# A change to a kernel

A Trainium2 kernel in Tile. Each change is traced through the code before it is run; then its result is given, and at the end why.

## The inputs

From the reference program:

~~~python
kernel_name = 'mk_adj_preln_d1_adj_256_f98fdc'
def setup_inputs(seed: int = 0):
    np.random.seed(seed)
    _w = jnp.asarray
    def _rec_inputs():
        import jax
        import jax.numpy as jnp
        _gk = jax.random.key(seed)
        x = -0.0005207 + 1.001 * jax.random.normal(jax.random.fold_in(_gk, 1), (3327, 256), jnp.float32)
        _a = jax.random.bernoulli(jax.random.fold_in(_gk, 2), 0.00120228, (3327, 3327))
        _a = jnp.logical_or(_a, jnp.eye(3327, dtype=bool))
        _af = _a.astype(jnp.float32)
        _af = _af * jax.random.uniform(jax.random.fold_in(_gk, 3), (3327, 3327), jnp.float32, 0.05, 1)
        adj = _af
        return x, adj
    x, adj = _rec_inputs()
    def _L0_gnn_setup():
        import jax, jax.numpy as jnp
        import numpy as np
        D_IN = 256
        D_ATTN = 64
        STEPS = 2
        TOP_P = 0.9
        TAU = 1.0
        LN_EPS = 1e-05
        N_NODES = 8192
        def _top_p_attention(X, W1, W2, W3):
            q = X @ W1.T @ W2.T
            k = X @ W3.T
            logits = q @ k.T / TAU
            probs = jax.nn.softmax(logits, axis=-1)
            idx = jnp.argsort(-probs, axis=-1)
            sp = jnp.take_along_axis(probs, idx, axis=-1)
            cs = jnp.cumsum(sp, axis=-1)
            keep_sorted = cs - sp < TOP_P
            rows = jnp.arange(probs.shape[0])[:, None]
            mask = jnp.zeros(probs.shape, dtype=bool).at[rows, idx].set(keep_sorted)
            A = probs * mask
            return A / jnp.maximum(A.sum(-1, keepdims=True), 1e-12)
        key = jax.random.key(seed)
        ks = jax.random.split(key, 8)
        N, d, da, steps = (N_NODES, D_IN, D_ATTN, STEPS)
        X = jax.random.normal(ks[0], (N, d), dtype=jnp.float32)
        S = jax.random.uniform(ks[1], (N, N), dtype=jnp.float32)
        W1 = jax.random.normal(ks[2], (da, d), dtype=jnp.float32) / np.sqrt(d)
        W2 = jax.random.normal(ks[3], (da, da), dtype=jnp.float32) / np.sqrt(da)
        W3 = jax.random.normal(ks[4], (da, d), dtype=jnp.float32) / np.sqrt(d)
        U1 = jax.random.normal(ks[5], (steps, d, d), dtype=jnp.float32) / np.sqrt(d)
        U2 = jax.random.normal(ks[6], (steps, d, d), dtype=jnp.float32) / np.sqrt(d)
        ln_g = jnp.ones((d,), dtype=jnp.float32)
        ln_b = jnp.zeros((d,), dtype=jnp.float32)
        return {'X': X, 'S': S, 'W1': W1, 'W2': W2, 'W3': W3, 'U1': U1, 'U2': U2, 'ln_g': ln_g, 'ln_b': ln_b}
    _L0_gnn_all = _L0_gnn_setup()
    _L0_gnn_in = {k: v for k, v in _L0_gnn_all.items() if k in ('W1', 'W2', 'W3', 'U1', 'U2', 'ln_g', 'ln_b', )}
    del _L0_gnn_all
    return {
        "x": x,
        "adj": adj,
        "L0_gnn_W1": _L0_gnn_in["W1"],
        "L0_gnn_W2": _L0_gnn_in["W2"],
        "L0_gnn_W3": _L0_gnn_in["W3"],
        "L0_gnn_U1": _L0_gnn_in["U1"],
        "L0_gnn_U2": _L0_gnn_in["U2"],
        "L0_gnn_ln_g": _L0_gnn_in["ln_g"],
        "L0_gnn_ln_b": _L0_gnn_in["ln_b"],
    }
~~~

## The kernel

This version passes the check below. Parts that the changes do not touch are left out, as marked.

~~~python
import math
from contextlib import ExitStack
import concourse.bass as bass
import concourse.tile as tile
from concourse import mybir
from concourse.masks import make_identity
from concourse._compat import with_exitstack
F32 = mybir.dt.float32
I32 = mybir.dt.int32
I16 = mybir.dt.int16
U8 = mybir.dt.uint8
AF = mybir.ActivationFunctionType
ALU = mybir.AluOpType
AX = mybir.AxisListType
PSUM = bass.MemoryType.PSUM
P = 128
N = 3327
D = 256
DA = 64
NT = (N + P - 1) // P
NP = NT * P
ND = D // P
TOP_P = 0.9
LN_EPS = 1e-5
SCALE = 1.9
BITS = 27
FIRST = 2.0 ** -7
# ... lines 28 to 42 left out
):
    nc = tc.nc
    const = ctx.enter_context(tc.tile_pool(name="const", bufs=1))
    nodes = ctx.enter_context(tc.tile_pool(name="nodes", bufs=1))
    epool = ctx.enter_context(tc.tile_pool(name="e", bufs=4))
    scan = ctx.enter_context(tc.tile_pool(name="scan", bufs=1))
    adjp = ctx.enter_context(tc.tile_pool(name="adjp", bufs=2))
    tpool = ctx.enter_context(tc.tile_pool(name="tpool", bufs=2))
    row = ctx.enter_context(tc.tile_pool(name="row", bufs=2))
    small = ctx.enter_context(tc.tile_pool(name="small", bufs=4))
    ps_l = ctx.enter_context(tc.tile_pool(name="ps_l", bufs=2, space=PSUM))
    ps_t = ctx.enter_context(tc.tile_pool(name="ps_t", bufs=2, space=PSUM))
    ps_a = ctx.enter_context(tc.tile_pool(name="ps_a", bufs=1, space=PSUM))
    ps_r = ctx.enter_context(tc.tile_pool(name="ps_r", bufs=1, space=PSUM))
    ps_m = ctx.enter_context(tc.tile_pool(name="ps_m", bufs=2, space=PSUM))
    x0 = nodes.tile([P, NT, D + 1], F32, tag="x0", name="x0")
    xf1 = nodes.tile([P, NT, D], F32, tag="xf1", name="xf1")
    xa1 = nodes.tile([P, NT, D + 1], F32, tag="xa1", name="xa1")
    kT = nodes.tile([DA, NP], F32, tag="kT", name="kT")
    rrs = nodes.tile([P, NT], F32, tag="rrs", name="rrs")
# ... lines 63 to 67 left out
    ident = const.tile([P, P], F32, tag="ident", name="ident")
    make_identity(nc, ident)
    w1 = const.tile([P, ND, DA], F32, tag="w1", name="w1")
    w3 = const.tile([P, ND, DA], F32, tag="w3", name="w3")
    w2 = const.tile([DA, DA], F32, tag="w2", name="w2")
# ... lines 73 to 75 left out
    u1 = const.tile([P, 2, ND, D], F32, tag="u1", name="u1")
    u2 = const.tile([P, 2, ND, D], F32, tag="u2", name="u2")
    gam = const.tile([P, D], F32, tag="gam", name="gam")
    bet = const.tile([P, D], F32, tag="bet", name="bet")
    for n in range(2):
        nc.scalar.dma_start(u1[:, n], u1t[n].rearrange("(c p) e -> p c e", p=P))
        nc.scalar.dma_start(u2[:, n], u2t[n].rearrange("(c p) e -> p c e", p=P))
    nc.scalar.dma_start(gam, ln_g.to_broadcast([P, D]))
    nc.scalar.dma_start(bet, ln_b.to_broadcast([P, D]))
    nc.gpsimd.memset(x0[:, :, D : D + 1], 1.0)
    nc.gpsimd.memset(xa1[:, :, D : D + 1], 1.0)
    mhalf = const.tile([P, 1], F32, tag="mhalf", name="mhalf")
    nc.gpsimd.memset(mhalf, -0.5)
    def mean_rstd(rows):
        st = small.tile([P, 6], F32, tag="bn", name="st")
        mv = small.tile([P, 2], F32, tag="mv", name="mv")
        rstd = small.tile([P, 1], F32, tag="rstd", name="rstd")
        nc.vector.bn_stats(st, rows)
        nc.vector.bn_aggr(mv, st)
        nc.gpsimd.tensor_scalar(rstd, mv[:, 1:2], LN_EPS, None, ALU.add)
        nc.gpsimd.tensor_tensor(rstd, rstd, mhalf, ALU.pow)
        return mv[:, 0:1], rstd
    def transposed(rows):
        pt = ps_t.tile([P, 4, P], F32, tag="pt", name="pt")
        for c in range(ND):
            nc.tensor.transpose(pt[:, c, :], rows[:, c * P : (c + 1) * P], ident)
        xT = row.tile([P, ND, P], F32, tag="xT", name="xT", bufs=4)
        nc.scalar.copy(xT, pt[:, :ND, :])
        return xT
    def weights(xa, t, z):
        xT = transposed(xa[:, t, :D])
        pq = ps_m.tile([P, D], F32, tag="pm", name="pq")
        for c in range(ND):
            nc.tensor.matmul(pq[:DA, :P], w1[:, c, :], xT[:, c, :], start=c == 0, stop=c == ND - 1)
        q1 = row.tile([DA, P], F32, tag="q1", name="q1")
        nc.scalar.copy(q1, pq[:DA, :P])
        pq2 = ps_m.tile([P, D], F32, tag="pm", name="pq2")
        nc.tensor.matmul(pq2[:DA, :P], w2, q1, start=True, stop=True)
        qT = row.tile([DA, P], F32, tag="qT", name="qT")
        nc.scalar.copy(qT, pq2[:DA, :P])
        e = epool.tile([P, NP], F32, tag="e", name="e")
        for j in range(0, NP, 512):
            w = min(512, NP - j)
            pl = ps_l.tile([P, 512], F32, tag="pl", name="pl")
            nc.tensor.matmul(pl[:, :w], qT, kT[:, j : j + w], start=True, stop=True)
            nc.scalar.copy(e[:, j : j + w], pl[:, :w])
        bias = small.tile([P, 1], F32, tag="bias", name="bias")
        nc.vector.tensor_reduce(bias, e[:, :N], AX.X, ALU.max, negate=True)
        nc.vector.tensor_scalar(bias, bias, math.log(SCALE), None, ALU.add)
        nc.scalar.activation(e[:, :N], e[:, :N], AF.Exp, bias=bias, accum_out=z)
        nc.gpsimd.memset(e[:, N:NP], 0.0)
        return e
    def nucleus(es, z):
        n = len(es)
        thr = small.tile([P, 2], F32, tag="thr", name="thr")
        cand = small.tile([P, 2], F32, tag="cand", name="cand")
        ncand = small.tile([P, 2], F32, tag="ncand", name="ncand")
        over = small.tile([P, 2], F32, tag="over", name="over")
        cnt = small.tile([P, 2], F32, tag="cnt", name="cnt")
        mass = small.tile([P, 2], F32, tag="mass", name="mass")
        low = small.tile([P, 2], I32, tag="low", name="low")
# ... lines 137 to 139 left out
        for k in range(BITS - 1, -1, -1):
            nc.vector.tensor_scalar(ncand, cand, -1.0, None, ALU.mult)
            for a in range(n):
                ja = scan.tile([P, NP], U8, tag="ja", name="ja")
                nc.scalar.activation(ja, es[a], AF.Relu, bias=ncand[:, a : a + 1],
                                     accum_out=over[:, a : a + 1])
                jv = scan.tile([P, NP], U8, tag="jv", name="jv")
                nc.vector.tensor_scalar(jv, es[a], cand[:, a : a + 1], None, ALU.is_ge, ALU.add,
                                        accum_out=cnt[:, a : a + 1])
            nc.vector.tensor_tensor(mass, cand, cnt, ALU.mult)
# ... lines 150 to 154 left out
        rc = small.tile([P, 2], F32, tag="rc", name="rc")
        nc.vector.reciprocal(rc, cand)
        nc.vector.tensor_scalar(ncand, cand, -1.0, None, ALU.mult)
        lim = small.tile([P, 2], F32, tag="lim", name="lim")
        for a in range(n):
            c = slice(a, a + 1)
            e = es[a]
            nc.vector.scalar_tensor_tensor(e, e, cand[:, c], e, ALU.is_ge, ALU.mult,
                                           accum_out=mass[:, c])
            eq = scan.tile([P, NP], U8, tag="jv", name="eq")
            nc.vector.tensor_scalar(eq, e, cand[:, c], None, ALU.is_equal)
            nth = scan.tile([P, NP], I16, tag="nth", name="nth")
            nc.vector.tensor_tensor_scan(nth, eq, eq, 0.0, ALU.add, ALU.max)
            nc.vector.tensor_sub(lim[:, c], thr[:, c], mass[:, c])
            nc.vector.scalar_tensor_tensor(lim[:, c], lim[:, c], rc[:, c], nth[:, NP - 1 : NP],
                                           ALU.mult, ALU.add)
            nc.vector.tensor_scalar(lim[:, c], lim[:, c], 1.0, None, ALU.add)
            nc.vector.scalar_tensor_tensor(eq, nth, lim[:, c], eq, ALU.is_ge, ALU.mult)
            nc.vector.scalar_tensor_tensor(e, eq, ncand[:, c], e, ALU.mult, ALU.add)
    def attend(e, xa, dst):
        pa = ps_a.tile([P, D + 1], F32, tag="pa", name="pa")
        for j0 in range(0, NT, 4):
            w = min(4, NT - j0)
            pt = ps_t.tile([P, 4, P], F32, tag="pt", name="pt")
            for j in range(w):
                nc.tensor.transpose(pt[:, j, :], e[:, (j0 + j) * P : (j0 + j + 1) * P], ident)
            eT = tpool.tile([P, 4, P], F32, tag="eT", name="eT", bufs=3)
            nc.scalar.copy(eT[:, :w, :], pt[:, :w, :])
            for j in range(w):
                nc.tensor.matmul(pa, eT[:, j, :], xa[:, j0 + j, :],
                                 start=j0 + j == 0, stop=j0 + j == NT - 1)
        ra = small.tile([P, 1], F32, tag="ra", name="ra")
        nc.vector.reciprocal(ra, pa[:, D : D + 1])
        nc.scalar.mul(dst, pa[:, :D], ra)
    def diffuse(xf, t, w, dst):
        pr = ps_r.tile([P, D + 1], F32, tag="pr", name="pr")
        half = NT // 2
        for h in range(2):
            at = adjp.tile([P, half, P], F32, tag="at", name="at")
            nc.sync.dma_start(at, adj[t, :, h * half : (h + 1) * half, :])
            for j in range(half):
                jj = h * half + j
                nc.tensor.matmul(pr[:, :w], at[:, j, :], xf[:, jj, :w],
                                 start=jj == 0, stop=jj == NT - 1)
        if w > D:
            rs = small.tile([P, 1], F32, tag="rs", name="rs")
            nc.vector.tensor_scalar(rs, pr[:, D : D + 1], 1.0, None, ALU.add)
            nc.vector.reciprocal(rrs[:, t : t + 1], rs)
        nc.vector.tensor_tensor(dst, pr[:, :D], xf[:, t, :D], ALU.add)
        nc.gpsimd.tensor_scalar(dst, dst, rrs[:, t : t + 1], None, ALU.mult)
    for t in range(NT):
        mean, rstd = mean_rstd(x0[:, t, :D])
        nc.vector.tensor_scalar(x0[:, t, :D], x0[:, t, :D], mean, rstd, ALU.subtract, ALU.mult)
        nc.vector.tensor_scalar(x0[:, t, :D], x0[:, t, :D], 0.0, None, ALU.max)
    def finish(t, xf2, xa2):
        parts = (
            (transposed(xf1[:, t, :]), u1, 0),
            (transposed(xa1[:, t, :D]), u2, 0),
            (transposed(xf2), u1, 1),
            (transposed(xa2), u2, 1),
        )
        pz = ps_m.tile([P, D], F32, tag="pm", name="pz")
        for i, (xT, u, n) in enumerate(parts):
            for c in range(ND):
                nc.tensor.matmul(pz, xT[:, c, :], u[:, n, c, :],
                                 start=i == 0 and c == 0, stop=i == 3 and c == ND - 1)
        y = row.tile([P, D], F32, tag="y", name="y")
        nc.vector.tensor_tensor(y, pz, x0[:, t, :D], ALU.add)
        xr = row.tile([P, D], F32, tag="xr", name="xr")
        nc.sync.dma_start(xr, x[t * P : (t + 1) * P])
        nc.gpsimd.tensor_tensor(xr, xr, bet, ALU.add)
        mean, rstd = mean_rstd(y)
        nc.vector.tensor_scalar(y, y, mean, rstd, ALU.subtract, ALU.mult)
        nc.gpsimd.tensor_tensor(y, y, gam, ALU.mult)
        nc.gpsimd.tensor_tensor(y, y, xr, ALU.add)
        h = min(P, N - t * P)
        nc.sync.dma_start(out[t * P : t * P + h], y[:h])
    groups = [tuple(range(t, min(NT, t + 2))) for t in range(0, NT, 2)]
    for step in range(2):
        xa = (x0, xa1)[step]
        xf = (x0, xf1)[step]
        for t in range(NT):
            xT = transposed(xa[:, t, :D])
            pk = ps_m.tile([P, D], F32, tag="pm", name="pk")
            for c in range(ND):
                nc.tensor.matmul(pk[:DA, :P], w3[:, c, :], xT[:, c, :],
                                 start=c == 0, stop=c == ND - 1)
            nc.scalar.copy(kT[:, t * P : (t + 1) * P], pk[:DA, :P])
        def start(g):
            z = small.tile([P, 2], F32, tag="z", name="z")
            return z, [weights(xa, t, z[:, i : i + 1]) for i, t in enumerate(groups[g])]
        ready = start(0)
        for g, ts in enumerate(groups):
            z, es = ready
            if g + 1 < len(groups):
                ready = start(g + 1)
            xf2s = []
            for t in ts:
                if step == 0:
                    diffuse(xf, t, D + 1, xf1[:, t, :])
                else:
                    xf2s.append(row.tile([P, D], F32, tag="xf2", name="xf2"))
                    diffuse(xf, t, D, xf2s[-1])
            nucleus(es, z)
            for i, t in enumerate(ts):
                if step == 0:
                    attend(es[i], xa, xa1[:, t, :D])
                else:
                    xa2 = row.tile([P, D], F32, tag="xa2", name="xa2")
                    attend(es[i], xa, xa2)
                    finish(t, xf2s[i], xa2)
import itertools
BIG = 1.0e30
SEG = 168
NSEG = -(-NP // SEG)
ROUNDS = (5, 6)
PG = (0.72168716, 3.51308980, -3.48705157)
PK = (3.57528079, -2.54929187, 0.86603878)
OFFSET = (18.0, 14.0)
TOPK = 8 * max(ROUNDS)
LNY = 0.25 * math.log(0.72)
SQG, SQK = ((c[0], c[1] / (2 * c[0]), c[2] - c[1] ** 2 / (4 * c[0])) for c in (PG, PK))
HALF = NT // 2
PARTS = -(-NT // 4)
AHEAD = (1, 2)
UNCOUNTED = ((NT - 2, NT - 1), (NT - 1,))
EARLY = (11, 18, NT)
CUT = 4
AD = 4
DIRECT = 4
LIST = 16
KT = DIRECT + 2
IN_ORDER = mybir.DependencyInfo(mybir.DependencyClass.NoSync, mybir.DependencyReason.DATA)
NONE = NP - 1
@with_exitstack
def guess_graph_layer(ctx, tc, x, adj, w1t, w2t, w3t, u1t, u2t, ln_g, ln_b, out, flag):
    nc = tc.nc
    const = ctx.enter_context(tc.tile_pool(name="const", bufs=1))
    nodes = ctx.enter_context(tc.tile_pool(name="nodes", bufs=1))
    scan = ctx.enter_context(tc.tile_pool(name="scan", bufs=1))
    adjp = ctx.enter_context(tc.tile_pool(name="adjp", bufs=3))
    tpool = ctx.enter_context(tc.tile_pool(name="tpool", bufs=3))
    row = ctx.enter_context(tc.tile_pool(name="row", bufs=1))
    dram = ctx.enter_context(tc.tile_pool(name="dram", bufs=1, space=bass.MemoryType.DRAM))
    small = ctx.enter_context(tc.tile_pool(name="small", bufs=4))
    ps_l = ctx.enter_context(tc.tile_pool(name="ps_l", bufs=2, space=PSUM))
    ps_t = ctx.enter_context(tc.tile_pool(name="ps_t", bufs=2, space=PSUM))
    ps_a = ctx.enter_context(tc.tile_pool(name="ps_a", bufs=1, space=PSUM))
    ps_r = ctx.enter_context(tc.tile_pool(name="ps_r", bufs=1, space=PSUM))
    V, G, S, PE = nc.vector, nc.gpsimd, nc.scalar, nc.tensor
# ... lines 305 to 307 left out
    x0 = nodes.tile([P, NT, D], F32, tag="x0", name="x0")
    xw = nodes.tile([P, NT, D], F32, tag="xw", name="xw")
    keys = [nodes.tile([P, HALF, P], F32, tag=f"k{s}", name=f"k{s}") for s in range(2)]
    qry = nodes.tile([P, HALF, P], F32, tag="qry", name="qry")
    es = [nodes.tile([P, NP], F32, tag=f"e{k}", name=f"e{k}") for k in range(4)]
    es += [x0.rearrange("p t d -> p (t d)")[:, k * NP : (k + 1) * NP] for k in range(2)]
    rrs = nodes.tile([P, NT], F32, tag="rrs", name="rrs")
    for t0 in range(0, NT, 2):
        nc.sync.dma_start(
            x0[:, t0 : t0 + 2], x[t0 * P : (t0 + 2) * P].rearrange("(t p) d -> p t d", p=P)
        )
    ident = const.tile([P, P], F32, tag="ident", name="ident")
    make_identity(nc, ident)
    wk = const.tile([P, ND, 3 * DA], F32, tag="wk", name="wk")
# ... lines 322 to 325 left out
    w2d = const.tile([P, P], F32, tag="w2d", name="w2d")
# ... lines 327 to 329 left out
    u1 = const.tile([P, ND, 2, D], F32, tag="u1", name="u1")
    u2 = const.tile([P, ND, 2, D], F32, tag="u2", name="u2")
    gam = const.tile([P, D], F32, tag="gam", name="gam")
    bet = const.tile([P, D], F32, tag="bet", name="bet")
    for n in range(2):
        nc.scalar.dma_start(u1[:, :, n], u1t[n].rearrange("(c p) e -> p c e", p=P))
    for n in range(2):
        nc.scalar.dma_start(u2[:, :, n], u2t[n].rearrange("(c p) e -> p c e", p=P))
    nc.scalar.dma_start(gam, ln_g.to_broadcast([P, D]))
    nc.scalar.dma_start(bet, ln_b.to_broadcast([P, D]))
    uh = es[3][:, : 4 * (2 * D + 1)].rearrange("p (n d) -> p n d", n=4)
    G.memset(uh[:, :, 2 * D :], 1.0)
    for e in es[:4]:
        G.memset(e[:, N:NP], 0.0)
    half = const.tile([P, 3], F32, tag="half", name="half")
    for k, c in enumerate((-0.5, 0.5, -1.0)):
        G.memset(half[:, k : k + 1], c)
    one = const.tile([P, 7], F32, tag="one", name="one")
    for k, c in enumerate((1.0, -1.0, 5.0e-4, SQG[1], SQK[1], math.log(10.0), LNY)):
        G.memset(one[:, k : k + 1], c)
    of_s = const.tile([P, 4], F32, tag="of_s", name="of_s")
    for k, c in enumerate((SQG[0], SQG[2], -SQK[0], -SQK[2])):
        G.memset(of_s[:, k : k + 1], c)
    ones = const.tile([P, 1], F32, tag="ones", name="ones")
    G.memset(ones, 1.0)
    fl = const.tile([P, 1], F32, tag="fl", name="fl")
    G.memset(fl, 0.0)
    gsum = const.tile([DA, 2, DA + 1], F32, tag="gsum", name="gsum")
    G.memset(gsum, 0.0)
    krs = const.tile([P, 2, DA + 1], F32, tag="krs", name="krs")
    G.memset(krs[:, :, DA : DA + 1], 1.0)
    upto = const.tile([P, P], F32, tag="upto", name="upto")
    G.memset(upto, 1.0)
    G.affine_select(upto, upto, pattern=[[1, P]], compare_op=ALU.is_gt, fill=0.0, base=0,
                    channel_multiplier=-1)
    place = const.tile([P, P], F32, tag="place", name="place")
    G.iota(place, pattern=[[1, P]], base=0, channel_multiplier=0, allow_small_or_imprecise_dtypes=True)
    part = const.tile([P, 1], F32, tag="part", name="part")
    G.iota(part, pattern=[[1, 1]], base=0, channel_multiplier=1, allow_small_or_imprecise_dtypes=True)
    back = const.tile([P, NT], F32, tag="back", name="back")
    G.iota(back, pattern=[[-1, NT]], base=NONE, channel_multiplier=-NT, allow_small_or_imprecise_dtypes=True)
    lists = const.tile([P, NT, LIST + 1], F32, tag="lists", name="lists")
    ends = const.tile([P, NT], F32, tag="ends", name="ends")
    over = const.tile([P, NT], F32, tag="over", name="over")
    index = const.tile([P, NT, DIRECT + 1], I32, tag="index", name="index")
    ax = dram.tile([NT, P, D], F32, tag="ax", name="ax")
    bx = dram.tile([P, NT, D + 1], F32, tag="bx", name="bx")
    vx = dram.tile([P, NT, D], F32, tag="vx", name="vx")
    sx = dram.tile([NT, P, D], F32, tag="sx", name="sx")
    cx = dram.tile([NT, P, KT * P], F32, tag="cx", name="cx")
    qm = const.tile([P, 2, 2 * DA + 2], F32, tag="qm", name="qm")
    rec = const.tile([P, 2, 4, NT], F32, tag="rec", name="rec")
    bb = const.tile([P, TOPK + 1], F32, tag="bb", name="bb")
    G.memset(bb[:, 0:1], 0.0)
    pw = ps_t.tile([P, 4, P], F32, tag="pt", name="pw")
    PE.transpose(pw[:, 0, :], w2d, ident)
    w2x = const.tile([P, P], F32, tag="w2x", name="w2x")
    S.copy(w2x, pw[:, 0, :])
    def spread_of(rows):
        st = small.tile([P, 6], F32, tag="bn", name="st")
        mv = small.tile([P, 2], F32, tag="mv", name="mv")
        V.bn_stats(st, rows)
        V.bn_aggr(mv, st)
        return mv
    def inverse(mv):
        rstd = small.tile([P, 1], F32, tag="rstd", name="rstd")
        G.tensor_scalar(rstd, mv[:, 1:2], LN_EPS, None, ALU.add)
        G.tensor_tensor(rstd, rstd, half[:, :1], ALU.pow)
        return rstd
    def transposed(rows, pt=None, xT=None):
        if pt is None:
            pt = ps_t.tile([P, 4, P], F32, tag="pt", name="pt")
        for c in range(ND):
            PE.transpose(pt[:, c, :], rows[:, c * P : (c + 1) * P], ident)
        if xT is None:
            xT = tpool.tile([P, ND, P], F32, tag="xT", name="xT", bufs=2)
        S.copy(xT, pt[:, :ND, :])
        return xT
    def prep(step, xT, t):
        j, h = divmod(t, 2)
        pk = ps_t.tile([P, 4, P], F32, tag="pt", name="pk")
        for c in range(ND):
            PE.matmul(pk[:, 0, :], wk[:, c, h * DA : h * DA + P], xT[:, c, :], start=c == 0, stop=c == ND - 1)
        for c in range(ND):
            PE.matmul(pk[:, 1, :DA], xT[:, c, :], wk[:, c, :DA], start=c == 0, stop=c == ND - 1)
        lo, hi = slice(0, DA), slice(DA, P)
        kp, qp = ((lo, hi), (hi, lo))[h]
        kr = krs[:, t % 2, :]
        S.copy(kr[:, :DA], pk[:, 1, :DA])
        S.copy(keys[step][kp, j, :], pk[kp, 0, :])
        S.copy(qry[qp, j, :], pk[qp, 0, :])
        if t in UNCOUNTED[step]:
            return
        yield
        pg = ps_t.tile([P, 4, P], F32, tag="pt", name="pg")
        PE.matmul(pg[:DA, 0, : DA + 1], kr[:, :DA], kr, start=True, stop=True)
        gt = small.tile([DA, DA + 1], F32, tag="gt", name="gt", bufs=2)
        S.copy(gt, pg[:DA, 0, : DA + 1])
        G.tensor_tensor(gsum[:, step, :], gsum[:, step, :], gt, ALU.add)
    def moments(step):
        gs = small.tile([DA, DA + 1], F32, tag="gs", name="gs", bufs=1)
        n = sum(rows_of(t) for t in range(NT) if t not in UNCOUNTED[step])
        V.tensor_scalar(gs, gsum[:, step, :], 1.0 / n, None, ALU.mult)
        pq = ps_t.tile([P, 4, P], F32, tag="pt", name="pq")
        PE.matmul(pq[:, 0, : DA + 1], w2x[:DA, :], gs, start=True, stop=True)
        V.tensor_copy(qm[:, step, :DA], w2d[:, :DA])
        V.tensor_copy(qm[:, step, DA : 2 * DA + 1], pq[:, 0, : DA + 1])
        V.tensor_scalar(qm[:, step, 2 * DA + 1 :], pq[:, 0, DA : DA + 1], -1.0, None, ALU.mult)
    def project(step, t, queries=True, law=True):
        j, h = divmod(t, 2)
        qp = slice(DA, P) if h == 0 else slice(0, DA)
        pq = ps_t.tile([P, 4, P], F32, tag="pt", name="pq")
        pm = pq[:, 1:3, :].rearrange("p a b -> p (a b)")[:, : 2 * DA + 2]
        qT = ms = None
        if queries:
            PE.matmul(pq[:, 0, :], w2d[qp, :], qry[qp, j, :], start=True, stop=True)
        if law:
            PE.matmul(pm, qry[qp, j, :], qm[qp, step, :], start=True, stop=True)
        if queries:
            qT = tpool.tile([P, P], F32, tag="qT", name="qT", bufs=3)
            S.copy(qT, pq[:, 0, :])
        if not law:
            return qT, ms
        mq = small.tile([P, 2 * DA + 2], F32, tag="mq", name="mq", bufs=2)
        S.copy(mq, pm)
        yield
        ms = small.tile([P, 9], F32, tag="ms", name="ms")
# ... lines 457 to 467 left out
    def weights(step, t, live, known=True):
        r = dict(Z=rec[:, step, 3, t : t + 1])
        qT, r["ms"] = yield from project(step, t, law=known)
        yield
        r["e"] = e = es[(2, 3, 0, 1, 4, 5)[t % 6] if step else t % 4]
        r["za"] = za = small.tile([P, CUT + 1], F32, tag="za", name="za")
        live[step, t] = r
        w = HALF * P
        wd = w // CUT
        for n in range(CUT):
            c = n * wd
            pl = ps_l.tile([P, 2, 512], F32, tag="pl", name="pl")
            for a in range(2):
                p = slice(a * DA, (a + 1) * DA)
                PE.matmul(pl[:, a, :wd], qT[p, :],
                          keys[step][p].rearrange("p a b -> p (a b)")[:, c : c + wd],
                          start=True, stop=True)
            if n < CUT - 1:
                S.activation(e.rearrange("p (a n) -> p a n", a=2)[:, :, c : c + wd], pl[:, :, :wd],
                             AF.Exp, accum_out=za[:, n : n + 1])
                yield
            else:
                S.activation(e.rearrange("p (a n) -> p a n", a=2)[:, :, c : w - 1], pl[:, :, : wd - 1],
                             AF.Exp, accum_out=za[:, n : n + 1])
                S.activation(e[:, w - 1 : w], pl[:, 0, wd - 1 : wd], AF.Exp, accum_out=za[:, n + 1 :])
    def guessed(r, g):
        r["col"] = col = lambda k: g[:, k : k + 1]
        ms = r["ms"]
        S.activation(r["za"], r["za"], AF.Copy, accum_out=r["Z"])
        S.activation(col(0), r["Z"], AF.Ln)
        S.activation(col(2), col(0), AF.Relu, scale=-0.25, bias=ms[:, 7:8])
        S.activation(col(2), col(2), AF.Exp, scale=-1.0, bias=con(6))
        S.activation(col(3), col(2), AF.Square, bias=con(3))
        S.activation(col(9), col(3), AF.Exp, scale=ms[:, 3:4], bias=ms[:, 8:9])
        return col
    def con(k):
        return one[:, k : k + 1]
    def through(e, f, guess, sign, total):
        ja = scan.tile([P, NP], U8, tag="ja", name="ja")
        S.activation(ja, e, f, bias=guess, scale=sign, accum_out=total)
    def measured_once(r):
        e, ms = r["e"], r["ms"]
        col = guessed(r, small.tile([P, 17], F32, tag="g", name="g"))
        S.activation(col(4), col(2), AF.Square, bias=con(4))
        S.activation(col(11), col(4), AF.Identity, scale=ms[:, 5:6], bias=ms[:, 6:7])
        S.activation(col(1), col(0), AF.Exp, scale=-1.0, bias=con(5))
# ... lines 514 to 519 left out
        oa = small.tile([P, 3], F32, tag="oa", name="oa")
# ... lines 521 to 526 left out
        S.activation(col(6), col(4), AF.Ln, scale=col(1), bias=con(2))
        S.activation(col(3), col(4), AF.Square, scale=col(1), bias=con(1))
        S.activation(col(3), col(3), AF.Ln, scale=0.5, bias=col(10))
        S.activation(col(3), col(3), AF.Identity, scale=-1.0, bias=col(6))
        S.activation(col(3), col(3), AF.Exp, scale=col(11))
# ... lines 532 to 537 left out
    def measured_twice(r):
        e, ms = r["e"], r["ms"]
        col = guessed(r, small.tile([P, 18], F32, tag="g", name="g"))
        S.activation(col(1), col(0), AF.Exp, scale=-1.0, bias=con(5))
# ... lines 542 to 547 left out
        oa = small.tile([P, 3], F32, tag="oa", name="oa")
# ... lines 549 to 551 left out
        yield
        V.tensor_scalar(col(3), oa[:, 1:2], float(NP), col(7), ALU.add, ALU.mult)
        V.tensor_scalar(col(4), col(3), oa[:, 0:1], 0.0, ALU.subtract, ALU.max)
        S.activation(col(6), col(4), AF.Ln, scale=col(1), bias=con(2))
        S.activation(col(6), col(6), AF.Exp, scale=col(11))
        S.activation(col(13), col(6), AF.Copy, scale=col(9))
# ... lines 558 to 566 left out
        S.activation(col(2), d1, AF.Abs, scale=col(1), bias=con(1))
        S.activation(col(2), col(2), AF.Ln, scale=0.2, bias=col(10))
        S.activation(col(3), d1, AF.Ln, scale=col(1), bias=con(2))
        S.activation(col(2), col(2), AF.Identity, scale=-1.0, bias=col(3))
# ... lines 571 to 577 left out
        S.activation(col(3), col(2), AF.Exp, scale=col(11))
        yield
        V.tensor_scalar(col(6), oa[:, 2:3], NP - 61.0, BIG, ALU.is_gt, ALU.mult)
        V.tensor_scalar(col(12), d1, col(1), 0.35, ALU.mult, ALU.is_lt)
        V.scalar_tensor_tensor(col(6), col(12), BIG, col(6), ALU.mult, ALU.add)
        V.tensor_scalar(col(16), col(3), col(13), col(6), ALU.mult, ALU.add)
    def measured(step, r):
        return measured_twice(r) if step else measured_once(r)
    def settle(step, t, r):
        e, col, Z = r["e"], r["col"], r["Z"]
        n = 8 * ROUNDS[step]
        d2 = small.tile([P, 1], F32, tag="d2", name="d2")
        need = small.tile([P, 1], F32, tag="need", name="need")
        w = scan.tile([P, NP], F32, tag="w", name="w")
        V.scalar_tensor_tensor(w, e, col(16), e, ALU.is_lt, ALU.mult, accum_out=d2)
        V.tensor_scalar(need, Z, -0.1, d2, ALU.mult, ALU.add)
        yield
        cand = small.tile([P, NSEG * 8], F32, tag="cand", name="cand", bufs=1)
        for s in range(NSEG):
            V.max(cand[:, 8 * s : 8 * s + 8], w[:, s * SEG : min(NP, (s + 1) * SEG)])
            if s in (NSEG // 2 - 1, NSEG - 1):
                yield
        at = lambda k: rec[:, step, k, t : t + 1]
        V.tensor_reduce(at(0), cand.rearrange("p (s k) -> p s k", k=8)[:, :, 7], AX.X, ALU.max)
        for k in range(ROUNDS[step]):
            b8 = bb[:, 1 + 8 * k : 9 + 8 * k]
            V.max(b8, cand)
            if k < ROUNDS[step] - 1:
                V.match_replace(cand, b8, cand, 0.0)
            if k == 2:
                yield
        b = bb[:, 1 : n + 1]
        cum = small.tile([P, TOPK], F32, tag="cum", name="cum", bufs=1)
        V.tensor_tensor_scan(cum[:, :n], bb[:, :n], bb[:, :n], 0.0, ALU.add, ALU.max)
        dr = small.tile([P, TOPK], F32, tag="dr", name="dr", bufs=1)
        V.tensor_scalar(dr[:, :n], cum[:, :n], need, None, ALU.is_ge)
# ... lines 614 to 616 left out
        r["ra"] = ra = small.tile([P, 1], F32, tag="ra", name="ra")
        V.scalar_tensor_tensor(e, e, at(1), e, ALU.is_ge, ALU.mult, accum_out=ra)
# ... lines 619 to 622 left out
    def prove(step):
        v8, t, tn, Z = (rec[:, step, k, :] for k in range(4))
        ok = small.tile([P, NT], F32, tag="cum", name="ok", bufs=1)
        o2 = small.tile([P, NT], F32, tag="dr", name="o2", bufs=1)
        V.tensor_tensor(ok, v8, t, ALU.is_lt)
        V.tensor_tensor(o2, tn, t, ALU.is_lt)
        V.tensor_tensor(ok, ok, o2, ALU.mult)
        for a, c, op in ((tn, 0.0, ALU.is_gt), (t, 0.5 * BIG, ALU.is_lt),
                         (Z, 1.0e-30, ALU.is_gt), (Z, BIG, ALU.is_lt)):
            V.scalar_tensor_tensor(ok, a, c, ok, op, ALU.mult)
        V.tensor_scalar(ok, ok, 0.5, None, ALU.is_lt)
        n = N - (NT - 1) * P
        f = small.tile([P, 1], F32, tag="f", name="f")
        V.tensor_reduce(f, ok[:, : NT - 1], AX.X, ALU.add)
        V.tensor_tensor(fl, fl, f, ALU.add)
        V.tensor_tensor(fl[:n], fl[:n], ok[:n, NT - 1 :], ALU.add)
        if step == 0:
            V.tensor_scalar(ok, lists[:, :, LIST - 1], 0.0, None, ALU.is_gt)
            V.scalar_tensor_tensor(ok, ends, float(P), ok, ALU.is_gt, ALU.add)
            V.tensor_reduce(f, ok, AX.X, ALU.add)
            V.tensor_tensor(fl, fl, f, ALU.add)
    class Sums:
        def __init__(self, step, live, xa, ahead):
            self.step, self.live, self.xa, self.ahead = step, live, xa, ahead
            self.turned, self.eT, self.out = 0, {}, {}
        def turn(self, g, made):
            while self.turned <= min(g + self.ahead, PARTS * (made + 1) - 1):
                t, k = divmod(self.turned, PARTS)
                e, j0 = self.live[self.step, t]["e"], 4 * k
                w = min(4, NT - j0)
                pt = ps_t.tile([P, 4, P], F32, tag="pt", name="pt")
                for j in range(w):
                    PE.transpose(pt[:, j, :], e[:, (j0 + j) * P : (j0 + j + 1) * P], ident)
                eT = tpool.tile([P, 4, P], F32, tag="eT", name="eT", bufs=3)
                S.copy(eT[:, :w, :], pt[:, :w, :])
                self.eT[self.turned] = eT
                self.turned += 1
        def sum(self, g):
            t, k = divmod(g, PARTS)
            if k == 0:
                self.pa = ps_a.tile([P, 2 * D], F32, tag="pa", name="pa")[:, :D]
            eT = self.eT.pop(g)
            for c in range(4 * k, min(4 * k + 4, NT)):
                j = c % HALF * 2 + c // HALF
                PE.matmul(self.pa, eT[:, c - 4 * k, :], self.xa[:, j, :], start=c == 0, stop=c == NT - 1)
            if k < PARTS - 1:
                return None
            n = P if self.step else rows_of(t)
            dst = row.tile([P, D], F32, tag="xa", name="xa", bufs=2)
            if n < P:
                V.memset(dst, 0.0)
            S.activation(dst[:n], self.pa[:n], AF.Copy, scale=self.live.pop((self.step, t))["ra"][:n])
            return t, dst
    def listed():
        for t in range(NT):
            fm = small.tile([P, NT], F32, tag="fm", name="fm", bufs=2)
            for j0 in range(0, NT, AD):
                n = min(AD, NT - j0)
                at = adjp.tile([P, AD, P], F32, tag="at", name="at", bufs=2)
                nc.sync.dma_start(at[:, :n], adj[t, :, j0 : j0 + n, :])
                V.tensor_reduce(fm[:, j0 : j0 + n], at[:, :n], AX.X, ALU.max, apply_absolute_value=True)
                if j0 + n < NT:
# ... lines 685 to 692 left out
            of = small.tile([P, LIST], F32, tag="of", name="of", bufs=2)
# ... lines 694 to 697 left out
    def packed(t):
        assert t in done
        ls, end, ov = lists[:, t, :], ends[:, t : t + 1], over[:, t : t + 1]
        pb = ps_t.tile([P, 4, P], F32, tag="pt", name="pb")
        PE.matmul(pb[:, 0, :1], upto, ov, start=True, stop=True)
        S.copy(ls[:, LIST:], pb[:, 0, :1])
        yield
        V.tensor_tensor(end, ls[:, LIST:], ov, ALU.add)
        ohs[t] = oh = small.tile([P, P], F32, tag="oh", name="oh", bufs=2)
        V.tensor_scalar(oh, place, end, None, ALU.is_lt)
        V.scalar_tensor_tensor(oh, place, ls[:, LIST:], oh, ALU.is_ge, ALU.mult)
    def gathered(t):
        oh = ohs.pop(t)
        ls, n = lists[:, t, :], LIST - DIRECT
        po = ps_t.tile([P, 4, P], F32, tag="pt", name="po")
        PE.matmul(po[:, 0, : n + 1], oh, ls[:, DIRECT:], start=True, stop=True)
        lo = small.tile([P, n + 1], F32, tag="lo", name="lo", bufs=2)
        S.copy(lo, po[:, 0, : n + 1])
        yield
        nth = small.tile([P, 1], F32, tag="nth", name="nth")
        V.tensor_scalar(nth, lo[:, n:], -1.0, part, ALU.mult, ALU.add)
        of = small.tile([P, LIST], F32, tag="of", name="of", bufs=2)
        V.scalar_tensor_tensor(of[:, :n], place[:, :n], nth, lo[:, :n], ALU.is_equal, ALU.mult, accum_out=nth)
        V.tensor_scalar(index[:, t, DIRECT:], nth, -1.0, float(NONE), ALU.mult, ALU.add)
        ac = adjp.tile([P, KT, P], F32, tag="ac", name="ac", bufs=2)
        nc.sync.dma_start(ac[:, KT - 1, :], adj[t, :, t, :])
        acs[t] = ac
        G.tensor_tensor(ac[:, KT - 1, :], ac[:, KT - 1, :], ident, ALU.add)
# ... lines 726 to 731 left out
    def fetched(table, t, w):
        xg = adjp.tile([P, KT - 1, D + 1], F32, tag="xg", name="xg", bufs=2)
        rows = table.rearrange("p j d -> (p j) d")
        for k in range(KT - 1):
            G.indirect_dma_start(out=xg[:, k, :w], out_offset=None, in_=rows,
                                 in_offset=bass.IndirectOffsetOnAxis(ap=index[:, t, k : k + 1], axis=0))
        return xg
    def diffuse(ac, xg, own, w):
        pr = ps_r.tile([P, 2 * D], F32, tag="pr", name="pr")
        for k in range(KT):
            PE.matmul(pr[:, :w], ac[:, k, :], own if k == KT - 1 else xg[:, k, :w],
                      start=k == 0, stop=k == KT - 1)
            if k < KT - 1:
                yield
        return pr
    def first_end(t):
        aT = transposed(live.pop(("r", t)))
        yield
        pz = ps_r.tile([P, 2 * D], F32, tag="pr", name="pz")
        for c in range(ND):
            PE.matmul(pz, aT[:, c, :], u2[:, c].rearrange("p n d -> p (n d)"), start=c == 0, stop=c == ND - 1)
        S.copy(xw[:, t, :], pz[:, D:])
        sv = row.tile([P, D], F32, tag="sv", name="sv", bufs=2)
        V.tensor_tensor(sv, pz[:, :D], x0[:, t, :], ALU.add)
        nc.sync.dma_start(sx[t], sv)
        yield
        yield from prep(1, aT, t)
    def finish(t, y, xa2):
        V.tensor_tensor(y, y, xa2, ALU.add)
        mv = spread_of(y)
        yield
        xr = row.tile([P, D], F32, tag="xr", name="xr", bufs=1)
        nc.sync.dma_start(xr, x[t * P : (t + 1) * P])
        rstd = inverse(mv)
        yield
        V.tensor_scalar(y, y, mv[:, 0:1], rstd, ALU.subtract, ALU.mult)
        G.tensor_tensor(xr, xr, bet, ALU.add)
        G.tensor_tensor(y, y, gam, ALU.mult)
        G.tensor_tensor(y, y, xr, ALU.add)
        yield
        h = min(P, N - t * P)
        nc.sync.dma_start(out[t * P : t * P + h], y[:h])
    live, ohs, acs, xgs, done = {}, {}, {}, {}, []
    none = iter(())
    def run(work, n=99):
        for _ in range(n):
            next(work, None)
    def returned(work):
        while True:
            try:
                next(work)
            except StopIteration as end:
                return end.value[1]
    hT = xw.rearrange("p t (c r) -> p t c r", r=P)
    def products():
        for t in range(NT):
            pool, tag = ((ps_a, "pa"), (ps_r, "pr"))[t % 2]
            pz = pool.tile([P, 2 * D], F32, tag=tag, name="pz")
            for c in range(ND):
                PE.matmul(pz, hT[:, t, c, :], u1[:, c].rearrange("p n d -> p (n d)"),
                          start=c == 0, stop=c == ND - 1)
            u = uh[:, t % 4, :]
            (V.tensor_copy if t < EARLY[1] else S.copy)(u[:, : 2 * D], pz)
            nc.sync.dma_start(ax[t], u[:, :D])
            nc.sync.dma_start(bx[:, t, :], u[:, D:])
            yield
    lister, product = listed(), products()
    begun = [weights(0, t, live, False) for t in range(3)]
    ready = []
    for t in range(NT + 2):
        if t < NT:
            mv = spread_of(x0[:, t, :])
            rstd = inverse(mv)
            nm = small.tile([P, 1], F32, tag="nm", name="nm")
            G.tensor_scalar(nm, mv[:, 0:1], rstd, -1.0, ALU.mult, ALU.mult)
            S.activation(x0[:, t, :], x0[:, t, :], AF.Relu, bias=nm, scale=rstd)
            pl = ps_l.tile([P, 2, 512], F32, tag="pl", name="pl")
            pt = pl.rearrange("p a (b r) -> p (a b) r", r=P)[:, :4, :]
            ready.append(prep(0, transposed(x0[:, t, :], pt, hT[:, t]), t))
        if 0 <= t - 1 < NT:
            next(ready[t - 1], None)
        if t >= 2:
            next(ready[t - 2], None)
        for n, t0 in enumerate((8, 14, 20)):
            if 0 <= t - t0 < 3:
                run(begun[t - t0], 2 if n == 0 else 1)
        if t >= 6:
            run(lister, 2)
            if t % 2 == 0:
                run(product, 1)
        if t == NT:
            moments(0)
            for k in range(3):
                live[0, k]["ms"] = returned(project(0, k, queries=False))
    run(begun[0])
    run(packed(0))
    def spread(step, t):
        rr = rrs[:, t : t + 1]
        own = row.tile([P, D + 1], F32, tag="own", name="own", bufs=2)
        nc.sync.dma_start(*((own[:, :D], vx[:, t, :]) if step else (own, bx[:, t, :])))
        s1 = row.tile([P, D], F32, tag="s1", name="s1", bufs=4)
        nc.sync.dma_start(s1, (sx if step else ax)[t])
        a, w = acs.pop(t), D + 1 - step
        pr = yield from diffuse(a, xgs.pop(t), own[:, :w], w)
        if step == 0:
            nc.sync.dma_start(cx[t], a.rearrange("p k r -> p (k r)"))
        yield
        if step == 0:
            V.reciprocal(rr, pr[:, D : D + 1])
        V.scalar_tensor_tensor(s1, pr[:, :D], rr, s1, ALU.mult, ALU.add)
        if step == 0:
            nc.sync.dma_start(vx[:, t, :], s1)
        else:
            live["f", t] = s1
    def refetch(t):
        acs[t] = adjp.tile([P, KT, P], F32, tag="ac", name="ac", bufs=2)
        nc.sync.dma_start(acs[t].rearrange("p k r -> p (k r)"), cx[t])
        xgs[t] = fetched(vx, t, D)
        yield
    PLAN = (("mdsssa", "mdsssa", "edawwp", "sda", "mpdea", "mdgawwq", "emdgq"),
            ("cmss", "cnms", "wwnfd", "mdsss", "smwqdfg", "mqdfg", "mwdf"))
    LATE = (1, 4)
    trace, begin = nc.cur_bb.bb.instructions, len(nc.cur_bb.bb.instructions)
    work = dict(m=none, d=none, f=none)
    later = {}
    for step in range(2):
        sums = Sums(step, live, xw if step else x0, AHEAD[step])
        for i in range(-1, NT + 2):
            if step == 0 and i == NT - 3:
                begun = [weights(1, t, live, False) for t in range(3)]
            if step == 1 and i == -1:
                run(begun[0])
                prove(0)
                for e in es[4:]:
                    G.memset(e[:, N:NP], 0.0)
            work.update(
                n=work["m"],
                c=work["d"],
                d=settle(step, i, live[step, i]) if valid(i) else none,
                m=measured(step, live[step, i + 1]) if valid(i + 1) else none,
                s=spread(step, i - 2 + 2 * step) if valid(i - 2 + 2 * step) else none,
                w=later.pop((step, i + 2), none),
                e=first_end(i - 2) if step == 0 and valid(i - 2) else none,
                a=lister if step == 0 and i else none,
                p=packed(i + 1) if step == 0 and i >= 0 and valid(i + 1) else none,
                g=none if not valid(i + 2 * step) else refetch(i + 2) if step else gathered(i),
                b=none, q=none,
            )
            if i >= 0 and valid(i + 3):
                later[step, i + 3] = weights(step, i + 3, live)
                work["q"] = itertools.islice(later[step, i + 3], 2)
            if step == 0 and i >= NT - 2 and i < NT + 1:
                work["w"] = itertools.islice(begun[i - NT + 2], CUT - 1)
            if step == 0 and i >= NT - 3 and i < NT:
                work["q"] = itertools.islice(begun[i - NT + 3], 1)
            if i == -1:
                work["w"] = itertools.chain(begun[1], begun[2])
            if step == 0 and i < 1:
                work["b"] = itertools.islice(product, EARLY[i + 2] - EARLY[i + 1])
            if step == 1 and i == -1:
                work["g"] = itertools.chain(refetch(0), refetch(1))
            for k in range(PARTS):
                g = PARTS * (i - 1) + k - LATE[step]
                summing = valid(g // PARTS)
                if summing:
                    sums.turn(g, min(i, NT - 1))
                for c in "bb" + PLAN[step][k]:
                    next(work[c], None)
                if summing:
                    ended = sums.sum(g)
                    if ended and step == 0:
                        live["r", ended[0]] = ended[1]
                    elif ended:
                        work["f"] = finish(ended[0], live.pop(("f", ended[0])), ended[1])
            for c in "cnwqsepgb" if step else "dmwqsepgb":
                run(work[c])
            if step == 0 and i == NT:
                moments(1)
                for t in range(3):
                    live[1, t]["ms"] = returned(project(1, t, queries=False))
    run(work["f"])
    prove(1)
    for engine in (PE.engine, S.engine, V.engine):
        queue = [i for i in trace[begin:] if i.engine == engine]
        for one_, next_ in zip(queue, queue[1:]):
            tc.add_manual_dep(next_, one_.name, IN_ORDER, reason="order of the text")
    pf = ps_t.tile([P, 4, P], F32, tag="pt", name="pf")
    PE.matmul(pf[:1, 0, :1], fl, ones, start=True, stop=True)
    V.tensor_copy(flag, pf[:1, 0, :1])
@with_exitstack
def tile_graph_layer(ctx, tc, *args):
    keep = ctx.enter_context(tc.tile_pool(name="keep", bufs=1))
    flag = keep.tile([1, 1], I32, tag="flag", name="flag")
    guess_graph_layer(tc, *args, flag)
    failed = tc.nc.values_load(flag[0:1, 0:1], min_val=0, max_val=1 << 20)
    with tc.If(failed > 0):
        search_graph_layer(tc, *args)
def kernel(x, adj, L0_gnn_W1, L0_gnn_W2, L0_gnn_W3, L0_gnn_U1, L0_gnn_U2, L0_gnn_ln_g, L0_gnn_ln_b):
    import numpy as np
    import concourse.bacc as bacc
    from concourse.bass_utils import run_bass_kernel_spmd
    xp = np.zeros((NP, D), np.float32)
    xp[:N] = np.asarray(x)
    ap = np.zeros((NP, NP), np.float32)
    ap[:N, :N] = np.asarray(adj)
    given = {
# ... lines 938 to 949 left out
    for name, a in given.items():
        a = np.ascontiguousarray(a)
        arrays[f"in_{name}"] = a
        args.append(nc.dram_tensor(f"in_{name}", a.shape, mybir.dt.from_np(a.dtype), kind="ExternalInput").ap())
    args.append(nc.dram_tensor("out_0", (N, D), F32, kind="ExternalOutput").ap())
# ... lines 955 to 959 left out
~~~

## The check

Each version is built for the chip and then run in the instruction-level simulator with its race detector on. The run must end, and the outputs must be finite and agree with the reference within bounds. A version can fail by a data race, a semaphore race, a deadlock, NaN or inf, wrong values, a read of memory that it has not written, or a refusal by the build. The simulator fills memory that was never written with NaN and refuses most reads of bytes that still belong to an earlier tile. Tile gives a tile its slot at its first write; tiles of one tag take their slots in the order in which the code first writes them, while other ready work may be reordered; a deadlock over slots is found when the kernel is built. The race detector takes semaphore waits and drains, with what follows from them, as order. Queue order serves between TensorE's matmuls and transposes, except in the row-tile case below; on another engine it does not order a compute instruction's write after an earlier compute instruction's read, whatever the distance. It also counts as data races, when nothing orders them, two engines on one PSUM bank and 32-partition quadrant, reads included; two matmuls from different row tiles of one tiling mode into one bank and quadrant; and two Pool instructions in which different Q7 cores both read or both write the same 16 partitions, the cores being counted from each operand's start partition. A wait on an engine's compute instruction covers its earlier compute instructions. Most reads of SBUF or PSUM bytes last written under another tensor's name are refused, padding included.

## Change 1, to the kernel above

~~~diff
--- before.py
+++ after.py
@@ -279,6 +279,7 @@
 AHEAD = (1, 2)
 UNCOUNTED = ((NT - 2, NT - 1), (NT - 1,))
 EARLY = (11, 18, NT)
+TURN = (6, 18, NT)
 CUT = 4
 AD = 4
 DIRECT = 4
@@ -745,17 +746,24 @@
                 yield
         return pr
     def first_end(t):
-        aT = transposed(live.pop(("r", t)))
-        yield
-        pz = ps_r.tile([P, 2 * D], F32, tag="pr", name="pz")
-        for c in range(ND):
-            PE.matmul(pz, aT[:, c, :], u2[:, c].rearrange("p n d -> p (n d)"), start=c == 0, stop=c == ND - 1)
-        S.copy(xw[:, t, :], pz[:, D:])
-        sv = row.tile([P, D], F32, tag="sv", name="sv", bufs=2)
-        V.tensor_tensor(sv, pz[:, :D], x0[:, t, :], ALU.add)
-        nc.sync.dma_start(sx[t], sv)
-        yield
-        yield from prep(1, aT, t)
+        transposed(live.pop(("r", t)), xT=hT[:, t])
+        yield
+        yield from prep(1, hT[:, t], t)
+    def after_first():
+        for t in range(NT):
+            pool, tag = ((ps_a, "pa"), (ps_r, "pr"))[t % 2]
+            pz = pool.tile([P, 2 * D], F32, tag=tag, name="pz")
+            for c in range(ND):
+                PE.matmul(pz, hT[:, t, c, :], u2[:, c].rearrange("p n d -> p (n d)"), start=c == 0, stop=c == ND - 1)
+            (V.tensor_copy if TURN[0] <= t < TURN[1] else S.copy)(xw[:, t, :], pz[:, D:])
+            sv = row.tile([P, D], F32, tag="sv", name="sv", bufs=3)
+            if t < TURN[1]:
+                V.tensor_tensor(sv, pz[:, :D], x0[:, t, :], ALU.add)
+            else:
+                S.copy(sv, pz[:, :D])
+                G.tensor_tensor(sv, sv, x0[:, t, :], ALU.add)
+            nc.sync.dma_start(sx[t], sv)
+            yield
     def finish(t, y, xa2):
         V.tensor_tensor(y, y, xa2, ALU.add)
         mv = spread_of(y)
@@ -848,12 +856,12 @@
         nc.sync.dma_start(acs[t].rearrange("p k r -> p (k r)"), cx[t])
         xgs[t] = fetched(vx, t, D)
         yield
-    PLAN = (("mdsssa", "mdsssa", "edawwp", "sda", "mpdea", "mdgawwq", "emdgq"),
+    PLAN = (("mdsssa", "mdsssa", "eadwwp", "sda", "mpdea", "mdgawwq", "emdgq"),
             ("cmss", "cnms", "wwnfd", "mdsss", "smwqdfg", "mqdfg", "mwdf"))
     LATE = (1, 4)
     trace, begin = nc.cur_bb.bb.instructions, len(nc.cur_bb.bb.instructions)
     work = dict(m=none, d=none, f=none)
-    later = {}
+    later, finished = {}, after_first()
     for step in range(2):
         sums = Sums(step, live, xw if step else x0, AHEAD[step])
         for i in range(-1, NT + 2):
@@ -862,8 +870,6 @@
             if step == 1 and i == -1:
                 run(begun[0])
                 prove(0)
-                for e in es[4:]:
-                    G.memset(e[:, N:NP], 0.0)
             work.update(
                 n=work["m"],
                 c=work["d"],
@@ -888,6 +894,12 @@
                 work["w"] = itertools.chain(begun[1], begun[2])
             if step == 0 and i < 1:
                 work["b"] = itertools.islice(product, EARLY[i + 2] - EARLY[i + 1])
+            if step == 0 and i == NT + 1 or step == 1 and i < 1:
+                n = (i + 1 if step else -1) + 1
+                work["b"] = itertools.islice(finished, TURN[n] - (TURN[n - 1] if n else 0))
+            if step == 1 and i == 1:
+                for e in es[4:]:
+                    G.memset(e[:, N:NP], 0.0)
             if step == 1 and i == -1:
                 work["g"] = itertools.chain(refetch(0), refetch(1))
             for k in range(PARTS):
~~~

### Trace

1. The diff, hunk by hunk:
   - `TURN = (6, 18, NT)` is a new constant.
   - `first_end(t)` now transposes into `hT[:, t]`, a view of `xw[:, t, :]`, and no longer uses PSUM tag `pr`, `sv` or `sx`.
   - `after_first()` is new. It alternates PSUM tags `pa` (pool `ps_a`, bufs=1) and `pr` (pool `ps_r`, bufs=1), and writes `xw`, `sv` (now bufs=3) and DRAM `sx[t]`.
   - `PLAN[0][2]` goes from `edawwp` to `eadwwp`.
   - `finished = after_first()` is created.
   - The padding memset of `es[4:]` moves from step 1, i=-1 to step 1, i=1.
   - `work["b"]` gets slices of `finished` at step 0, i=NT+1 and at step 1, i=-1 and 0.

2. Sizes. NT = (3327+127)//128 = 26, HALF = 13, PARTS = 7. The slices are:
   - Step 0, i=27: n = 0, so 6 items (t=0..5).
   - Step 1, i=-1: n = 1, 18-6 = 12 items (t=6..17).
   - Step 1, i=0: n = 2, 26-18 = 8 items (t=18..25).

   The total is 26, so every t is covered once.

3. Does the new `hT[:, t]` write destroy something still wanted by `products()`? The prologue runs `product` at t=6,8,...,26, which is 11 items and equals EARLY[0]. Step 0 adds 7 at i=-1 and 8 at i=0, making 26. The first `first_end` is at i=2 (`e=first_end(i - 2)`). All reads of the old contents precede in the text, and Tile tracks them as a write after a read. This is harmless.

4. Does `after_first` read `hT[:, t]` before `first_end(t)` writes it? At step 0, i=27, it takes t=0..5, written at i=2..7. `first_end(25)` runs at i=27 from k=2, after `sum(181)` has stored `live["r", 25]` at k=0. Tile 25 is taken by `after_first` only at step 1, i=0. `prep(1, hT[:, t], t)` reads the transposed rows in the same i as they are written, and is drained by `run(work["e"])`. At i=27 that concerns only t=25. So `xw[:, t, :]` is overwritten by its product only after both readers. The matmul inputs are SBUF F32, the output is [128, 512] F32 = 2 KiB, one bank. The GpSimd add touches `sv` and `x0`, both SBUF, so the rule that GpSimd has no PSUM access holds.

5. Moved memset. `es[4]` and `es[5]` are views of `x0`. `after_first` still reads `x0[:, t, :]` through step 1, i=0, and the memset comes at i=1. The first weight tile that uses `es[4]` has t%6 == 4, thus t=4, created at i=1 as `weights(step, i + 3, live)` and advanced only in the k loop, after the memset. Its Exp writes cover the N real columns; the padding is set before `settle` reads it at i=4. That move is sound.

6. `xw` and `sx` consumers in step 1. `Sums` step 1 has g = 7(i-1)+k-4, first valid at i=1, k=4, after all 26 `xw` tiles are written. `spread(1, i)` loads `sx[i]`: i=0 needs `sx[0]`, stored in step 0, i=27. `sv` with bufs=3 rather than 2 adds 1 KiB per partition. The full SBUF total cannot be formed from the printed lines.

7. The PSUM tags remain. Is `pa` free when `after_first` takes it at step 0, i=27? The loop is:
   `g = PARTS * (i - 1) + k - LATE[step]` and then, in order, `sums.turn(...)`, `for c in "bb" + PLAN[step][k]`, `sums.sum(g)`.
   At i=27, k=0: g = 7*26 + 0 - 1 = 181, so t=25 and part 6. The accumulator `self.pa` for t=25 was created at part 0, g=175, meaning 7(i-1)+k = 176, i=26, k=1. Parts 0 to 5 went out at i=26, k=1..6. Part 6, g=181, is issued only at the end of k=0 of i=27.
   Ahead of it, the first `b` runs `after_first` with t=0. It makes `pz` in `ps_a` under tag `pa`, and issues `PE.matmul(pz, hT[:, 0, c, :], ...)`.

8. What must happen for that matmul to start? `ps_a` has bufs=1. `pz` gets its slot at its first write, so it needs the older `pa` tile released. A release depends on all accessors of the tile, and these include the matmuls for c=24, 25 of part 6 and the `S.activation(dst[:n], self.pa[:n], AF.Copy, ...)`. All of them stand later in the text.

9. Could the scheduler issue part 6 first, since other ready work may be reordered? The lines after the loops forbid it:
   `queue = [i for i in trace[begin:] if i.engine == engine]` and `tc.add_manual_dep(next_, one_.name, IN_ORDER, ...)`, for PE among others. Each TensorE instruction depends on the one before it in the text. So the part 6 matmul waits for the `pz` matmul, the `pz` matmul waits for the slot, and the slot waits for the part 6 matmul. This is a cycle.

10. Did the earlier use of `b` have the same overlap? `product` ran at step 0, i=-1 and 0, where g = -15+k and -8+k, all negative, so no `pa` was open. `spread(0, i-2)` was also invalid there. The new slices lose that property.

11. Tag `pr` at the same place. At i=27, `s` is `spread(0, 25)`. In k=0 `mdsssa` advances `s` three times, so `diffuse` has issued k=0,1,2 of its 6 matmuls into its `pr`. In k=1, `bb` takes t=2 (`pa`) and t=3 (`pr`), while `diffuse` still has three matmuls to come. That is a second cycle of the same kind, on `ps_r`.

12. Step 1, i=0: k=0 takes t=18 and 19, then `cmss` opens `diffuse` for `spread(1, 0)` with two matmuls. k=1 takes t=20 and t=21, the latter needing `pr` again, with the four remaining matmuls behind it: a third cycle. At step 1, i=-1, `s` is none and g is negative, so the 12 items there fit.

13. PLAN swap: `a` before `d` only reorders the Vector text; nothing in the printed lines ties `listed` to `settle`. The deciding lines of `listed`, `settle` and `project` are partly left out, and the definition of `valid` is not printed. It is read here as 0 <= t < NT, as its uses for tile indices require. The finding does not rest on other hidden lines.

14. Weighing. Data order, shapes and the moved memset hold up. The slot cycle on `ps_a` at step 0, i=27, k=0 exists on every schedule, because the manual dependencies pin TensorE to text order, and two more cycles on `ps_r` follow. A slot deadlock is found while the kernel is built, before any value is computed. The forecast is a deadlock.

Verdict before the run: it deadlocks (chance of passing: 4 in 100).

### Result

The version deadlocked.

~~~text
DeadlockException: Deadlock detected!
Tile xr_10029 (needed by I-10030, InstDMACopy from kernel.py::772) is waiting for a slot of tag 'xr' (without tag= or offset=, a tile's tag is its name) of pool 'row' (bufs=1); all of that tag's slots are held by xr_9781.
Tile ac_9151 (needed by I-9152, InstDMACopy from kernel.py::856) is waiting for a slot of tag 'ac' (without tag= or offset=, a tile's tag is its name) of pool 'adjp' (bufs=2); all of that tag's slots are held by ac_8712, ac_9117.
Tile own_9397 (needed by I-9398, InstDMACopy from kernel.py::839) is waiting for a slot of tag 'own' (without tag= or offset=, a tile's tag is its name) of pool 'row' (bufs=2); all of that tag's slots are held by own_8928, own_9210.
Tile pz_8914 (needed by I-8915, InstMatmult from kernel.py::757) is waiting for a slot of tag 'pa' of pool 'ps_a' (bufs=1); all of that tag's slots are held by pa_8780.
If the tiles on a line above must be live at the same time, raise bufs= for their tag or give some of them another tag.
  line 967, in kernel: with tile.TileContext(nc) as tc:
~~~

## Trying a fix

Steps 7 to 9 found it: `pz_8914`, wanted by I-8915 at line 757, waits for bufs=1 tag `pa`, held by `pa_8780`, tile 25's open sum. The `xr`, `ac` and `own` lines likely follow. Steps 11 and 12 name the same slip on `pr`; the repair delays both slices.

~~~diff
--- before.py
+++ after.py
@@ -908,5 +908,5 @@
                 if summing:
                     sums.turn(g, min(i, NT - 1))
-                for c in "bb" + PLAN[step][k]:
+                for c in "bb" * (k > 4 or i != (0 if step else NT + 1)) + PLAN[step][k]:
                     next(work[c], None)
                 if summing:
~~~

At step 0, i=27, `sum(181)` closes `pa` at k=0 and `spread` reads `pr` last at k=3. At step 1, i=0, its seventh advance is at k=4. From k=5 both tags are free; four items go in the loop, the last two or four in the final `run`. All 26 products still precede the step 1 sums and the moved memset. Remaining risk: left-out lines, or a race that the deadlock hid. Chance of passing: 84 in 100.

The patched version passed the check.

The run confirms that holding `b` back until k=5 at step 0, i=27 and at step 1, i=0 leaves no deadlock and hides no second fault for this check; the patched version was not run on a chip. It cures the fault. It gives up interleaving those two slices with k=0 to 4, though `pa` alone is free from k=1 at i=27. It does not show separately whether `pr` would have deadlocked.

## Why change 1 failed

The deciding rule comes from `bufs=1` together with the `IN_ORDER` dependencies: a tile that needs a tag's only slot must not be first written, in TensorE text order, before the last matmul of the tile that holds it. ScalarE and VectorE are chained in the same way, so the new tile's read-out must not stand before the holder's read-out on the same engine either.

Before the change, `sums` had `pa` to itself once the `product` slices were done, and `first_end` took `pr` at k=4, after `spread` had read its own at k=3.

On a chip. The build stops while the instructions are being ordered, so no program exists and nothing reaches a chip.

The trace in hindsight. The forecast was right. Steps 7 to 9 decided it, and the message names the tag, pool and kind of wait that they predicted. The last sentence of step 10 is too wide: the slice at step 1, i=-1 keeps that property, as step 12 finds, and at step 1, i=0 only the part about `spread` is lost.

Steps 11 and 12 name further cycles on `ps_r`: at i=27 three of `diffuse`'s six matmuls remain when t=3 wants `pr`, and at step 1, i=0 four remain when t=21 does. Both counts recompute. The message does not name `pr`, so the result does not confirm these two; the patched version has neither. Step 13 rests partly on left-out lines of `listed` and `settle` and on a reading of `valid`. The patched version keeps `eadwwp` and passes, so the swap does not break this check there.

To carry over. When work that takes a `bufs=1` PSUM tag is interleaved into a loop whose TensorE instructions are chained in text order, check at each insertion point whether an accumulator of that tag is still open, with its last matmul or its read-out later in the text. Do this for every tag the work alternates between, including the iteration where a trailing part spills over.
